# A change to a kernel

A Trainium2 kernel in raw Bass. Each change is traced through the code before it is run; then its result is given, and at the end why.

## The kernel

This version passes the check below. Parts that the changes do not touch are left out, as marked.

~~~python
from contextlib import ExitStack
import concourse.bass as bass
from concourse import mybir
P = 128
F32 = mybir.dt.float32
F32R = mybir.dt.float32r
ALU = mybir.AluOpType
ACT = mybir.ActivationFunctionType
AX = mybir.AxisListType
EPS = 1e-5
def flamingo_gated_block(
    nc: bass.Bass,
    x: bass.AP,
    ctx_in: bass.AP,
    g_xattn: bass.AP,
    g_ffn: bass.AP,
    Wq: bass.AP,
    bq: bass.AP,
    Wkv: bass.AP,
    bkv: bass.AP,
    Wo: bass.AP,
    bo: bass.AP,
# ... lines 23 to 29 left out
):
    B, L, D = x.shape
    M, C = ctx_in.shape[1:]
    ROUNDS, _, E = Wg.shape
    F = W1.shape[2]
    H = 16
    DH = D // H
    SCALE = float(DH) ** -0.5
    HQ = 32 // DH
    NQ = P // 32
    VW = DH + 2
    HS = 3
    PT = -(-H * M // P)
    N = B * L
    CH = 512
    NC = N // CH
    TC = CH // P
    NF = F // P
    BG = B // TC
    STEPS = ROUNDS * NC
    HM = HQ * M
    GATE_OPS = 11
    assert L == P and D == P and H == HQ * NQ and N % CH == 0 and F == NF * P and B % TC == 0
    tiles = [min(P, H * M - P * c) for c in range(PT)]
    head0 = [min(P * c // M, H - HS) for c in range(PT)]
    assert all((P * c + n - 1) // M < h + HS for c, (n, h) in enumerate(zip(tiles, head0)))
    TG = [(0, 4), (4, 8), (8, PT)]
    PVS = [(0, 3), (3, 6), (6, 8), (8, PT)]
    assert M <= P and C <= P and TC * M <= CH and F == CH and NF == 4 and STEPS == B
    with ExitStack() as stack:
        def sb(name, shape, dt=F32):
            return stack.enter_context(nc.sbuf_tensor(name, shape, dt))
        def sem(name):
            return stack.enter_context(nc.semaphore(name))
        ps = stack.enter_context(nc.psum_tensor("ps", [P, 8, CH], F32))
        ident = sb("ident", [P, P])
        head_at = sb("head_at", [P, NQ, HQ])
        head_mask = sb("head_mask", [P, HQ])
        before = sb("before", [P, E, E])
        after = sb("after", [P, E, E])
# ... lines 70 to 72 left out
        NCOL = E * NF + E + 2
# ... lines 74 to 102 left out
        xn = sb("xn", [P, B, D])
# ... lines 104 to 108 left out
        k_hi = sb("k_hi", [P, 2, HQ * M], F32R)
        k_lo = sb("k_lo", [P, 2, HQ * M], F32R)
        row_head = sb("row_head", [P, PT, H])
        v_st = sb("v_st", [P, 2, PT, HS * VW])
        shifted = sb("shifted", [P, NQ, HM])
        prob = sb("prob", [P, H * M])
        probT = sb("probT", [P, PT, L])
        mx = sb("mx", [P, H])
        rden = sb("rden", [P, H])
        o_n = sb("o_n", [P, D])
        oT_sb = sb("oT_sb", [P, L])
        cur = sb("cur", [P, N])
        xnT = cur
        lga = sb("lga", [P, TC, E])
        lg = sb("lg", [P, TC, E])
        beat_ge = sb("beat_ge", [P, TC, E, E])
        beat_gt = sb("beat_gt", [P, TC, E, E])
# ... lines 126 to 129 left out
        th = sb("th", [P, TC, E])
        wgt = sb("wgt", [P, TC, E])
        cw = sb("cw", [P, TC, E])
        out_sb = xn
        attention = ExitStack()
        def early(name, shape, dt=F32):
            return attention.enter_context(nc.sbuf_tensor(name, shape, dt))
        pick_f = early("pick_f", [M, H + 1, M])
        pick = early("pick", [M, (H + 1) * M], F32R)
        vaug = early("vaug", [M, B, H, VW])
        v_hi = early("v_hi", [M, B, H, VW], F32R)
        v_lo = early("v_lo", [M, B, H, VW], F32R)
        v_blk = early("v_blk", [P, PT, B, HS * VW])
        ctx_sb = early("ctx_sb", [M, B, C])
        ctxT = early("ctxT", [C, B * M])
        attention.close()
        contrib = sb("contrib", [P, 2, CH])
        cwb_sb = sb("cwb_sb", [P, 2, CH])
        x_lo = sb("x_lo", [P, CH], F32R)
# ... lines 149 to 163 left out
        cols_ready = sem("cols_ready")
        headmask_ready = sem("headmask_ready")
        tg_ready = sem("tg_ready")
        ones_ready = sem("ones_ready")
        bn_step = sem("bn_step")
        mv_ready = sem("mv_ready")
        veps_ready = sem("veps_ready")
# ... lines 171 to 177 left out
        v_stage = sem("v_stage")
        v_split = sem("v_split")
# ... lines 180 to 188 left out
        exp_done = sem("exp_done")
        pt_done = sem("pt_done")
        pt_moved = sem("pt_moved")
        pv_done = sem("pv_done")
        rden_done = sem("rden_done")
        on_done = sem("on_done")
        oT_done = sem("oT_done")
        oT_moved = sem("oT_moved")
        wo_done = sem("wo_done")
        x1_done = sem("x1_done")
        st_done = sem("st_done")
# ... lines 200 to 219 left out
        fin_done = sem("fin_done")
        SC = 0
        TB = 4
        OB = ps[:, 6, 0:H * VW]
        OT = ps[:, 7, 0:L]
        AO = ps[:, 7, L:L + D]
        YB = 4
        CWB = ps[:, 6, :]
        LG = ps[:, 7, 0:TC * ROUNDS * 2 * E]
        LG_N = ROUNDS * 2 * E
        WS = E * F // B
        J_W, J_CTX, J_K, J_V = 0, 1, 1 + BG, 1 + 2 * BG
        J_XN, J_Q = 1 + 3 * BG, 1 + 4 * BG
        J_VF = 1 + 5 * BG
        JOBS = J_VF + PT
        on_dve = [J_V <= j < J_XN or J_VF <= j for j in range(JOBS)]
        NG = len(TG)
        def moved(eng, j):
            n = sum(d == on_dve[j] for d in on_dve[:j + 1])
            eng.wait_ge(pre_dve if on_dve[j] else pre_act, n)
        def bank(j):
            return ps[:, j % 8, :]
        COLS = bank(J_CTX)[:, TC * M:TC * M + NCOL]
        x_v = x.rearrange("b l d -> l b d")
# ... lines 244 to 248 left out
        def _(sp):
            sp.dma_start(wq_in[:, :], Wq).then_inc(wproj_ld, 16)
            sp.dma_start(wk_in[:, :], kv_v[0].rearrange("h d c -> h d c")).then_inc(wproj_ld, 16)
            sp.dma_start(wv_in[:, :], kv_v[1].rearrange("h d c -> h d c")).then_inc(wproj_ld, 16)
            sp.dma_start(wo_in[:, :], Wo).then_inc(wproj_ld, 16)
            for c in range(BG):
                sp.dma_start(x_sb[:, TC * c:TC * c + TC, :],
                             x_v[:, TC * c:TC * c + TC, :]).then_inc(x_in[c], 16)
            sp.dma_start(wg_in[:, :, :], Wg.rearrange("r h e -> h r e")).then_inc(moe_ld, 16)
            sp.dma_start(w1_in[:, :].rearrange("h (e f) -> h e f", e=E),
                         W1.rearrange("e h f -> h e f")).then_inc(moe_ld, 16)
            sp.dma_start(w2_in[:, :].rearrange("p (e k h) -> p e k h", e=E, k=NF),
                         W2.rearrange("e (k p) h -> p e k h", p=P)).then_inc(moe_ld, 16)
            for c in range(NC):
                sp.wait_ge(fin_done, c + 1)
                sp.dma_start(out_v[:, TC * c:TC * c + TC, :],
                             out_sb[:, TC * c:TC * c + TC, :]).then_inc(out_st, 16)
            sp.wait_ge(out_st, 16 * NC)
        @block.gpsimd
        def _(pool):
# ... lines 269 to 296 left out
            def rstd_of(n):
                pool.wait_ge(mv_ready, B * n)
                nc.gpsimd.tensor_scalar(veps[:, :], mv[:, :, 1], EPS, None, ALU.add).then_inc(veps_ready, 1)
                pool.wait_ge(veps_ready, n)
                nc.gpsimd.tensor_tensor(rstd[:, :], veps[:, :], minus_half[:, :], ALU.pow).then_inc(rstd_ready, 1)
            rstd_of(1)
            headm = head_mask[:, :].unsqueeze(2).to_broadcast([P, HQ, M])
            def stage_k(b, s, first=False):
                if not first:
                    pool.wait_ge(scores_done, 2 * b - 2)
                pool.wait_ge(k_stage, 3 * b)
                kb = kT[:, bass.ds(b * M, M)].unsqueeze(1).to_broadcast([P, HQ, M])
                nc.gpsimd.tensor_tensor(k_f[:, :, :], kb, headm, ALU.mult).then_inc(k_stage, 1)
                nc.gpsimd.tensor_tensor(k_hi[:, s, :].rearrange("p (h m) -> p h m", m=M), kb, headm,
                                        ALU.mult).then_inc(k_stage, 1)
                pool.wait_ge(k_stage, 3 * b + 2)
                nc.gpsimd.tensor_tensor(k_lo[:, s, :], k_f[:, :, :].rearrange("p h m -> p (h m)"), k_hi[:, s, :].bitcast(F32),
                                        ALU.subtract).then_inc(k_stage, 1)
            def stage_v(b, s):
                pool.wait_ge(pv_done, NG * b)
                nc.gpsimd.tensor_copy(v_st[:, s, :, :], v_blk[:, :, bass.ds(b, 1), :]
                                      .rearrange("p c b v -> p c (b v)")).then_inc(v_stage, 1)
            def split_w(b):
                s = bass.ds(b * WS, WS)
                pool.wait_ge(w_hi, 2 * b + 2)
                nc.gpsimd.tensor_tensor(w1_lo[:, s], w1_in[:, s], w1_hi[:, s].bitcast(F32),
                                        ALU.subtract).then_inc(w_split, 1)
                nc.gpsimd.tensor_tensor(w2_lo[:, s], w2_in[:, s], w2_hi[:, s].bitcast(F32),
                                        ALU.subtract).then_inc(w_split, 1)
            pool.wait_ge(headmask_ready, 1)
            moved(pool, J_K + BG - 1)
            stage_k(0, 0, first=True)
# ... lines 329 to 331 left out
            nc.gpsimd.tensor_scalar(bo_row[:, :], bo_row[:, :], tgates[:, 0:1], None,
                                    ALU.mult).then_inc(xres_step, 1)
            pool.wait_ge(xres_step, 1)
            for c in range(BG):
                pool.wait_ge(x_in[c], 16)
            nc.gpsimd.tensor_tensor(xres[:, :, :], x_sb[:, :, :],
                                    bo_row[:, :].unsqueeze(1).to_broadcast([P, B, D]),
                                    ALU.add).then_inc(xres_step, 1)
            pool.wait_ge(moe_ld, 16 * 3)
            moved(pool, JOBS - 1)
            def stage(b, s, last=False):
                stage_v(b, s)
                split_w(b)
                if not last:
                    stage_k(b + 2, s)
# ... lines 347 to 354 left out
            UNITS = STEPS * E
# ... lines 356 to 363 left out
        def _(act):
# ... lines 365 to 408 left out
            def move_pt(b, g):
                first, end = TG[g]
                act.wait_ge(pt_done, NG * b + g + 1)
                act.wait_ge(pv_done, NG * b + g + 1)
                nc.scalar.activation(probT[:, first:end, :], ps[:, TB + g % 2, 0:(end - first) * L]
                                     .rearrange("p (c l) -> p c l", l=L), ACT.Copy).then_inc(pt_moved, 1)
            def move_oT(b):
                act.wait_ge(oT_done, b + 1)
                nc.scalar.activation(oT_sb[:, :], OT, ACT.Copy).then_inc(oT_moved, 1)
            def split_w(b):
                w = bass.ds(b * WS, WS)
                nc.scalar.activation(w1_hi[:, w], w1_in[:, w], ACT.Copy).then_inc(w_hi, 1)
                nc.scalar.activation(w2_hi[:, w], w2_in[:, w], ACT.Copy).then_inc(w_hi, 1)
            def exponentials(b, half, first=False):
                cols = slice(half * 2 * HM, (half + 1) * 2 * HM)
                act.wait_ge(sub_done, 2 * b + half + 1)
                if not first:
                    act.wait_ge(pt_done, NG * b)
                nc.scalar.activation(prob[:, cols], shifted[:, :, :].rearrange("p q n -> p (q n)")[:, cols],
                                     ACT.Exp, scale=SCALE).then_inc(exp_done, 1)
            def stage_q(b, s, first=False):
                if not first:
                    act.wait_ge(scores_done, 2 * b - 2)
                for q in range(NQ):
                    rows = slice(32 * q, 32 * q + 32)
                    t = nc.scalar.activation(q_hi[rows, s, q, :], qT[rows, bass.ds(b * L, L)], ACT.Copy)
                t.then_inc(q_hi_done, 1)
            def attend(b, s, first=False, scores=True, queries=True):
                if queries:
                    stage_q(b + 2, s)
                split_w(b)
                for g in range(NG):
                    move_pt(b, g)
                if not first:
                    move_oT(b - 1)
                if scores:
                    exponentials(b + 1, 0)
                    exponentials(b + 1, 1)
            moved(act, J_Q + BG - 1)
            act.wait_ge(q_zero, 2)
            stage_q(0, 0, first=True)
            stage_q(1, 1, first=True)
            act.wait_ge(moe_ld, 16 * 3)
            exponentials(0, 0, first=True)
            exponentials(0, 1, first=True)
            attend(0, 0, first=True)
            attend(1, 1)
            with act.Fori(1, B // 2 - 1) as j:
                attend(2 * j, 0)
                attend(2 * j + 1, 1)
            attend(B - 2, 0, queries=False)
            attend(B - 1, 1, scores=False, queries=False)
            move_oT(B - 1)
            for c in range(NC):
                act.wait_ge(curT_done, c + 1)
                nc.scalar.activation(cur[:, CH * c:CH * (c + 1)], ps[:, 4 + c, :], ACT.Copy).then_inc(cur_ready, TC)
            def gelu(n, e, k):
                act.wait_ge(w1_done, n + 1)
                act.wait_ge(lo_done, n + 1)
                nc.scalar.activation(g_sb[:, k, :], ps[:, k, :], ACT.Gelu_apprx_tanh,
                                     bias=b1_c[:, e * NF + k:e * NF + k + 1]).then_inc(gelu_done, 1)
            def high(n, u, e, k):
                act.wait_ge(gelu_done, n + NF + 1)
                act.wait_ge(y_done, u + 1)
                nc.scalar.activation(h_hi[:, e % 2, k, :], g_sb[:, k, :], ACT.Copy).then_inc(hi_act, 1)
            def hidden(u, e, gate=None):
                n = u * NF
                gelu(n, e, 0)
                gelu(n + 1, e, 1)
                high(n + 1, u, e, 1)
                if gate is not None:
                    act.wait_ge(gate_step, GATE_OPS * (gate + 1))
                    nc.scalar.activation(th[:, :, :], half_d[:, :, :], ACT.Tanh).then_inc(th_done, 1)
                gelu(n + 2, e, 2)
                gelu(n + 3, e, 3)
                high(n + 3, u, e, 3)
            def move_cwb(u, e):
                act.wait_ge(cwb_done, u + 1)
                act.wait_ge(y_read, u + 1)
                nc.scalar.activation(cwb_sb[:, e % 2, :], CWB, ACT.Copy).then_inc(cwb_moved, 1)
# ... lines 489 to 500 left out
        def _(dve):
            dve.sem_inc(lo_done, NF)
            dve.sem_inc(y_read, 2)
            nc.vector.memset(vaug[:, :, :, DH:VW], 1.0).then_inc(ones_ready, 1)
            nc.vector.memset(v_blk[:, PT - 1, :, :], 0.0).then_inc(ones_ready, 1)
            def aggregate():
                for b in range(B):
                    last = nc.vector.bn_aggr(mv[:, b, :], stats[:, b, :])
                    last.then_inc(mv_ready, 1)
            def normalise(src, n):
                dve.wait_ge(rstd_ready, n)
                for b in range(B):
                    nc.vector.tensor_scalar(xn[:, b, :], src[:, b, :], mv[:, b, 0:1], rstd[:, b:b + 1],
                                            ALU.subtract, ALU.mult).then_inc(xn_ready, 1)
            nc.vector.memset(q_hi[:, :, :, :].bitcast(F32), 0.0).then_inc(q_zero, 1)
            nc.vector.memset(q_lo[:, :, :, :].bitcast(F32), 0.0).then_inc(q_zero, 1)
            def stage_q(b, s):
                dve.wait_ge(q_hi_done, b + 1)
                for q in range(NQ):
                    rows = slice(32 * q, 32 * q + 32)
                    t = nc.vector.tensor_tensor(q_lo[rows, s, q, :], qT[rows, bass.ds(b * L, L)],
                                                q_hi[rows, s, q, :].bitcast(F32), ALU.subtract)
                t.then_inc(q_lo_done, 1)
# ... lines 524 to 530 left out
            nc.vector.tensor_reduce(head_mask[:, :], head_at[:, :, :].rearrange("p q h -> p h q"), AX.X,
                                    ALU.add).then_inc(headmask_ready, 1)
            dve.wait_ge(small_ld, 16 * 3)
            normalise(x_sb, 1)
            for c in range(BG):
                dve.wait_ge(pre_mm, J_V + c + 1)
                nc.vector.tensor_tensor(
                    vaug[:, TC * c:TC * (c + 1), :, 0:DH],
                    bank(J_V + c)[0:M, :].rearrange("m (b h d) -> m b h d", b=TC, h=H),
                    bv_row[0:M, :].rearrange("m (h d) -> m h d", h=H).unsqueeze(1).to_broadcast([M, TC, H, DH]),
                    ALU.add).then_inc(pre_dve, 1)
            dve.wait_ge(ones_ready, 2)
            dve.wait_ge(pre_dve, BG)
            nc.vector.tensor_copy(v_hi[:, :, :, :], vaug[:, :, :, :]).then_inc(v_split, 1)
            dve.wait_ge(v_split, 1)
            nc.vector.tensor_tensor(v_lo[:, :, :, :], vaug[:, :, :, :], v_hi[:, :, :, :].bitcast(F32),
                                    ALU.subtract).then_inc(v_split, 1)
            for c in range(PT):
                n, h = tiles[c], head0[c]
                dve.wait_ge(pre_mm, J_VF + c + 1)
                nc.vector.tensor_tensor(
                    v_blk[0:n, c, :, :].rearrange("p b (h v) -> p b h v", v=VW),
                    bank(J_VF + c)[0:n, 0:B * HS * VW].rearrange("p (b h v) -> p b h v", b=B, v=VW),
                    row_head[0:n, c, h:h + HS].unsqueeze(1).unsqueeze(3).to_broadcast([n, B, HS, VW]),
                    ALU.mult).then_inc(pre_dve, 1)
            moved(dve, J_Q + BG - 1)
            dve.wait_ge(q_zero, 2)
# ... lines 558 to 562 left out
            nc.vector.tensor_tensor(wg_s[:, :, 1, :], wg_in[:, :, :], wg_s[:, :, 0, :].bitcast(F32),
                                    ALU.subtract).then_inc(wg_split, 1)
            mx_v = mx[:, :].rearrange("p (q h) -> p q h", q=NQ)
            o_v = OB.rearrange("p (h v) -> p h v", v=VW)
            def shift(b, half, first=False):
                two = slice(2 * half, 2 * half + 2)
                scores = ps[:, SC + 2 * half:SC + 2 * half + 2, 0:HM].rearrange("p q (h m) -> p q h m", m=M)
                dve.wait_ge(scores_done, 2 * b + half + 1)
                nc.vector.tensor_reduce(mx_v[:, two, :], scores, AX.X, ALU.max).then_inc(mx_done, 1)
                dve.wait_ge(mx_done, 2 * b + half + 1)
                if not first:
                    dve.wait_ge(exp_done, 2 * b + half - 1)
                nc.vector.tensor_tensor(shifted[:, two, :].rearrange("p q (h m) -> p q h m", m=M), scores,
                                        mx_v[:, two, :].unsqueeze(3).to_broadcast([P, 2, HQ, M]),
                                        ALU.subtract).then_inc(sub_done, 1)
            def normalise_o(b):
                dve.wait_ge(pv_done, NG * b + 2 * NG)
                nc.vector.reciprocal(rden[:, :], o_v[:, :, DH]).then_inc(rden_done, 1)
                dve.wait_ge(rden_done, b + 1)
                nc.vector.tensor_tensor(o_n[:, :].rearrange("p (h d) -> p h d", h=H), o_v[:, :, 0:DH],
                                        rden[:, :].unsqueeze(2).to_broadcast([P, H, DH]),
                                        ALU.mult).then_inc(on_done, 1)
            def add_residual(b):
                row = bass.ds(b * D, D)
                dve.wait_ge(wo_done, b + 1)
                nc.vector.scalar_tensor_tensor(out=x1_sb[:, :, :].rearrange("p b d -> p (b d)")[:, row], in0=AO,
                                               scalar=tgates[:, 0:1],
                                               in1=xres[:, :, :].rearrange("p b d -> p (b d)")[:, row],
                                               op0=ALU.mult, op1=ALU.add).then_inc(x1_done, 1)
            def attend(b, s, scores=True, queries=True, values=True, residual=True):
                if scores:
                    shift(b + 1, 0)
                if values:
                    normalise_o(b - 1)
                if scores:
                    shift(b + 1, 1)
                if queries:
                    stage_q(b + 2, s)
                if residual:
                    add_residual(b - 2)
# ... lines 603 to 610 left out
                attend(2 * j + 1, 1)
            attend(B - 2, 0, queries=False)
            attend(B - 1, 1, scores=False, queries=False)
            attend(B, 0, scores=False, queries=False)
            add_residual(B - 1)
            dve.wait_ge(x1_done, B)
            for b in range(B):
                nc.vector.bn_stats(stats[:, b, :], x1_sb[:, b, :]).then_inc(bn_step, 1)
# ... lines 619 to 622 left out
            def split_x(i):
                cc = cur[:, bass.ds((i % NC) * CH, CH)]
                dve.wait_ge(cur_ready, TC * i + TC)
                dve.wait_ge(w1_done, E * NF * i)
                nc.vector.tensor_copy(x_hi[:, :], cc).then_inc(x_hi_done, 1)
                dve.wait_ge(x_hi_done, i + 1)
                nc.vector.tensor_tensor(x_lo[:, :], cc, x_hi[:, :].bitcast(F32), ALU.subtract).then_inc(x_split, 1)
            def lo(n, e, k):
                nc.vector.tensor_tensor(h_lo[:, e % 2, k, :], g_sb[:, k, :],
                                        h_hi[:, e % 2, k, :].bitcast(F32), ALU.subtract).then_inc(lo_done, 1)
            def split_hidden(u, e, pair):
                k = 2 * pair
                n = u * NF + k
                dve.wait_ge(gelu_done, n + NF + 1)
                dve.wait_ge(y_done, u + 1)
                nc.vector.tensor_copy(h_hi[:, e % 2, k, :], g_sb[:, k, :]).then_inc(hi_dve, 1)
                dve.wait_ge(hi_dve, 2 * u + pair + 1)
                lo(n, e, k)
                dve.wait_ge(hi_act, 2 * u + pair + 1)
                lo(n + 1, e, k + 1)
            def share(u, e):
                dve.wait_ge(y_done, u + 3)
                dve.wait_ge(cwb_moved, u + 2)
                dve.wait_ge(cur_ready, B + u - 1)
                nc.vector.scalar_tensor_tensor(out=contrib[:, e % 2, :], in0=ps[:, YB + e % 2, :],
                                               scalar=b2_c[:, e:e + 1], in1=cwb_sb[:, e % 2, :],
                                               op0=ALU.add, op1=ALU.mult).then_inc(y_read, 1)
            def router(i):
                t = [GATE_OPS * i]
                def step(ins):
                    t[0] = t[0] + 1
                    ins.then_inc(gate_step, 1)
                def settle():
                    dve.wait_ge(gate_step, t[0])
# ... lines 657 to 687 left out
            def weights(i):
                dve.wait_ge(th_done, i + 1)
                nc.vector.tensor_scalar(wgt[:, :, :], th[:, :, :], 0.5, 0.5, ALU.mult,
                                        ALU.add).then_inc(wgt_done, 1)
                dve.wait_ge(wgt_done, i + 1)
                dve.wait_ge(cwb_moved, E * i + 1)
                nc.vector.scalar_tensor_tensor(out=cw[:, :, :], in0=rank[:, :, :], scalar=2.0,
                                               in1=wgt[:, :, :], op0=ALU.is_lt, op1=ALU.mult).then_inc(cw_ready, 1)
            def unit(i, e, last=False):
                u = i * E + e
                if e == E - 1 and not last:
                    router(i + 1)
                if not (last and e == E - 1):
                    split_hidden(u + 1, (e + 1) % E, 0)
                    if e == E - 2 and not last:
                        split_x(i + 1)
                    split_hidden(u + 1, (e + 1) % E, 1)
                if e == E - 1 and not last:
                    weights(i + 1)
                share(u, e)
# ... lines 708 to 724 left out
        def _(pe):
# ... lines 726 to 766 left out
            for c in range(BG):
                j = J_Q + c
                moved(pe, j - 8)
                moved(pe, J_XN + c)
                mm(bank(j), wT[:, 0, :], xnT[:, CH * c:CH * (c + 1)], start=True, stop=True).then_inc(pre_mm, 1)
            pe.wait_ge(v_split, 2)
            pe.wait_ge(pick_ready, 1)
            for c in range(PT):
                j = J_VF + c
                n, h = tiles[c], slice(head0[c], head0[c] + HS)
                moved(pe, j - 8)
                for m, v in enumerate((v_hi, v_lo)):
                    t = mm(bank(j)[0:n, 0:B * HS * VW].rearrange("p (b x) -> p b x", b=B), pick[:, P * c:P * c + n],
                           v[:, :, h, :].rearrange("m b h v -> m b (h v)"), start=m == 0, stop=m == 1)
                t.then_inc(pre_mm, 1)
            def scores(b, s, q, first=False):
                if q == 0:
                    pe.wait_ge(q_lo_done, b + 1)
                    pe.wait_ge(k_stage, 3 * b + 3)
                if q % 2 == 0 and not first:
                    pe.wait_ge(sub_done, 2 * b - 1 + q // 2)
                passes = ((q_hi, k_hi), (q_hi, k_lo), (q_lo, k_hi))
                for n, (qs, ks) in enumerate(passes):
                    t = mm(ps[:, SC + q, 0:HM], qs[:, s, q, :], ks[:, s, :], start=n == 0, stop=n == len(passes) - 1)
                if q % 2 == 1:
                    t.then_inc(scores_done, 1)
            def transpose_probs(b, g):
                pe.wait_ge(exp_done, 2 * b + (1 if TG[g][1] * P <= 2 * HM else 2))
                pe.wait_ge(pt_moved, NG * b + NG + (1 if g == 2 else 0))
                for k, c in enumerate(range(*TG[g])):
                    t = tr(ps[0:tiles[c], TB + g % 2, k * L:(k + 1) * L], prob[:, P * c:P * c + tiles[c]], ident[:, :])
                t.then_inc(pt_done, 1)
            def weigh_values(b, s, first, end):
                if first == 0:
                    pe.wait_ge(v_stage, b + 1)
                    pe.wait_ge(on_done, b)
                for c in range(first, end):
                    for g, tg in enumerate(TG):
                        if c == tg[0]:
                            pe.wait_ge(pt_moved, NG * b + g + NG + 1)
                    n, h = tiles[c], head0[c]
                    t = mm(OB[:, h * VW:(h + HS) * VW], probT[0:n, c, :], v_st[0:n, s, c, :],
                           start=c == 0, stop=c == PT - 1, skip_group_check=True)
                    if any(c == tg[1] - 1 for tg in TG):
                        t.then_inc(pv_done, 1)
            def transpose_o(b, first=False):
                pe.wait_ge(on_done, b + 1)
                if not first:
                    pe.wait_ge(x1_done, b)
                tr(OT, o_n[:, :], ident[:, :]).then_inc(oT_done, 1)
            def project_o(b):
                pe.wait_ge(oT_moved, b + 1)
                mm(AO, oT_sb[:, :], wT[:, 3, :], start=True, stop=True).then_inc(wo_done, 1)
            def attend(b, s, logits=True, values=True, project=True, probs=True):
                for q in range(NQ):
                    if logits:
                        scores(b + 1, 1 - s, q)
                    if q == 1 and project:
                        project_o(b - 2)
                    if values:
                        weigh_values(b - 1, 1 - s, *PVS[q])
                if probs:
                    for g in range(NG):
                        transpose_probs(b, g)
                if values:
                    transpose_o(b - 1, first=not project)
            moved(pe, JOBS - 1)
            for q in range(NQ):
                scores(0, 0, q, first=True)
# ... lines 836 to 840 left out
            attend(B - 2, 0)
            attend(B - 1, 1, logits=False)
            attend(B, 0, logits=False, probs=False)
            project_o(B - 1)
            pe.wait_ge(x1_done, B)
            for b in range(B):
                pe.wait_ge(xn_ready, B + b + 1)
# ... lines 848 to 850 left out
            def logits(i):
                pe.wait_ge(x_split, i + 1)
                pe.wait_ge(gate_step, GATE_OPS * i)
                for t in range(TC):
                    o = LG[:, t * LG_N:(t + 1) * LG_N]
                    wg = wg_s[:, :, :, :].rearrange("p r s e -> p (r s e)")
                    mm(o, x_hi[:, t * P:(t + 1) * P], wg, start=True, stop=False)
                    m = mm(o, x_lo[:, t * P:(t + 1) * P], wg, start=False, stop=True)
                m.then_inc(logits_done, 1)
            def up(u, e):
                for k in range(NF):
                    n = u * NF + k
                    w = slice(e * F + k * P, e * F + (k + 1) * P)
                    pe.wait_ge(gelu_done, n + 1)
                    mm(ps[:, k, :], w1_hi[:, w], x_hi[:, :], start=True, stop=False)
                    mm(ps[:, k, :], w1_hi[:, w], x_lo[:, :], start=False, stop=False)
                    mm(ps[:, k, :], w1_lo[:, w], x_hi[:, :], start=False, stop=True).then_inc(w1_done, 1)
            def spread(u, i, e):
                if e == 0:
                    pe.wait_ge(cw_ready, i + 1)
                pe.wait_ge(cwb_moved, u + 1)
                for t in range(TC):
                    m = tr(CWB[:, t * P:(t + 1) * P], cw[:, t, e:e + 1].to_broadcast([P, P]), ident[:, :])
                m.then_inc(cwb_done, 1)
            def down(u, e):
                pe.wait_ge(y_read, u + 1)
                yb = ps[:, YB + e % 2, :]
                for k in range(NF):
                    w = slice((e * NF + k) * D, (e * NF + k + 1) * D)
                    pe.wait_ge(lo_done, u * NF + k + NF + 1)
                    hh, hl = h_hi[:, e % 2, k, :], h_lo[:, e % 2, k, :]
                    mm(yb, w2_hi[:, w], hh, start=k == 0, stop=False)
                    mm(yb, w2_hi[:, w], hl, start=False, stop=False)
                    m = mm(yb, w2_lo[:, w], hh, start=False, stop=k == NF - 1)
                m.then_inc(y_done, 1)
# ... lines 886 to 910 left out
_INS = ["x", "ctx_768", "g_xattn", "g_ffn", "L0_xattn_Wq", "L0_xattn_bq", "L0_xattn_Wkv", "L0_xattn_bkv",
        "L0_xattn_Wo", "L0_xattn_bo", "L0_ffn_Wg", "L0_ffn_bg", "L0_ffn_W1", "L0_ffn_b1", "L0_ffn_W2", "L0_ffn_b2"]
def kernel(**inputs):
# ... lines 914 to 919 left out
    for name in _INS:
        a = _np.ascontiguousarray(inputs[name])
        arrays[f"in_{name}_dram"] = a
        args.append(nc.dram_tensor(f"in_{name}_dram", a.shape, _mybir.dt.from_np(a.dtype), kind="ExternalInput").ap())
    x = inputs["x"]
    args.append(nc.dram_tensor("out_0_dram", x.shape, _mybir.dt.float32, kind="ExternalOutput").ap())
# ... lines 926 to 929 left out
~~~

## The check

Each version is built for the chip and then run in the instruction-level simulator with its race detector on. The run must end, and the outputs must be finite and agree with the reference within bounds. A version can fail by a data race, a semaphore race, a deadlock, NaN or inf, wrong values, a read of memory that it has not written, or a refusal by the build. The simulator fills memory that was never written with NaN and refuses most reads of bytes that still belong to an earlier tile.

## Change 1, to the kernel above

~~~diff
--- before.py
+++ after.py
@@ -37,9 +37,9 @@
     SCALE = float(DH) ** -0.5
     HQ = 32 // DH
     NQ = P // 32
-    VW = DH + 2
-    HS = 3
     PT = -(-H * M // P)
+    HS = 4
+    H2 = 2 * P // M
     N = B * L
     CH = 512
     NC = N // CH
@@ -51,8 +51,11 @@
     GATE_OPS = 11
     assert L == P and D == P and H == HQ * NQ and N % CH == 0 and F == NF * P and B % TC == 0
     tiles = [min(P, H * M - P * c) for c in range(PT)]
-    head0 = [min(P * c // M, H - HS) for c in range(PT)]
-    assert all((P * c + n - 1) // M < h + HS for c, (n, h) in enumerate(zip(tiles, head0)))
+    head0 = [H2 * (c // 2) + c % 2 for c in range(PT)]
+    heads = [min(HS, H - h) for h in head0]
+    assert PT % 2 == 0 and all(h <= P * c // M and (P * c + n - 1) // M < h + k
+                               for c, (n, h, k) in enumerate(zip(tiles, head0, heads)))
+    VS = 2 * P + H2 * DH
     TG = [(0, 4), (4, 8), (8, PT)]
     PVS = [(0, 3), (3, 6), (6, 8), (8, PT)]
     assert M <= P and C <= P and TC * M <= CH and F == CH and NF == 4 and STEPS == B
@@ -109,16 +112,30 @@
         k_hi = sb("k_hi", [P, 2, HQ * M], F32R)
         k_lo = sb("k_lo", [P, 2, HQ * M], F32R)
         row_head = sb("row_head", [P, PT, H])
-        v_st = sb("v_st", [P, 2, PT, HS * VW])
+        v_st = sb("v_st", [P, 2, (PT + 2) * P])
         shifted = sb("shifted", [P, NQ, HM])
         prob = sb("prob", [P, H * M])
         probT = sb("probT", [P, PT, L])
         mx = sb("mx", [P, H])
-        rden = sb("rden", [P, H])
-        o_n = sb("o_n", [P, D])
+        den = sb("den", [P, H])
+        rden = sb("rden", [P, D])
+        rT_sb = sb("rT_sb", [P, L])
         oT_sb = sb("oT_sb", [P, L])
         cur = sb("cur", [P, N])
         xnT = cur
+        out_sb = xn
+        attention = ExitStack()
+        def early(name, shape, dt=F32):
+            return attention.enter_context(nc.sbuf_tensor(name, shape, dt))
+        pick_f = early("pick_f", [M, H + 1, M])
+        pick = early("pick", [M, (H + 1) * M], F32R)
+        v_sb = early("v_sb", [M, B, H, DH])
+        v_hi = early("v_hi", [M, B, H, DH], F32R)
+        v_lo = early("v_lo", [M, B, H, DH], F32R)
+        v_blk = early("v_blk", [P, PT, B, HS * DH])
+        ctx_sb = early("ctx_sb", [M, B, C])
+        ctxT = early("ctxT", [C, B * M])
+        attention.close()
         lga = sb("lga", [P, TC, E])
         lg = sb("lg", [P, TC, E])
         beat_ge = sb("beat_ge", [P, TC, E, E])
@@ -130,19 +147,6 @@
         th = sb("th", [P, TC, E])
         wgt = sb("wgt", [P, TC, E])
         cw = sb("cw", [P, TC, E])
-        out_sb = xn
-        attention = ExitStack()
-        def early(name, shape, dt=F32):
-            return attention.enter_context(nc.sbuf_tensor(name, shape, dt))
-        pick_f = early("pick_f", [M, H + 1, M])
-        pick = early("pick", [M, (H + 1) * M], F32R)
-        vaug = early("vaug", [M, B, H, VW])
-        v_hi = early("v_hi", [M, B, H, VW], F32R)
-        v_lo = early("v_lo", [M, B, H, VW], F32R)
-        v_blk = early("v_blk", [P, PT, B, HS * VW])
-        ctx_sb = early("ctx_sb", [M, B, C])
-        ctxT = early("ctxT", [C, B * M])
-        attention.close()
         contrib = sb("contrib", [P, 2, CH])
         cwb_sb = sb("cwb_sb", [P, 2, CH])
         x_lo = sb("x_lo", [P, CH], F32R)
@@ -164,7 +168,7 @@
         cols_ready = sem("cols_ready")
         headmask_ready = sem("headmask_ready")
         tg_ready = sem("tg_ready")
-        ones_ready = sem("ones_ready")
+        fill_done = sem("fill_done")
         bn_step = sem("bn_step")
         mv_ready = sem("mv_ready")
         veps_ready = sem("veps_ready")
@@ -190,10 +194,11 @@
         pt_done = sem("pt_done")
         pt_moved = sem("pt_moved")
         pv_done = sem("pv_done")
+        den_done = sem("den_done")
         rden_done = sem("rden_done")
-        on_done = sem("on_done")
-        oT_done = sem("oT_done")
-        oT_moved = sem("oT_moved")
+        rT_done = sem("rT_done")
+        rT_moved = sem("rT_moved")
+        oT_ready = sem("oT_ready")
         wo_done = sem("wo_done")
         x1_done = sem("x1_done")
         st_done = sem("st_done")
@@ -220,8 +225,8 @@
         fin_done = sem("fin_done")
         SC = 0
         TB = 4
-        OB = ps[:, 6, 0:H * VW]
-        OT = ps[:, 7, 0:L]
+        OT = ps[:, 6, 0:L]
+        RT = ps[:, 7, 0:L]
         AO = ps[:, 7, L:L + D]
         YB = 4
         CWB = ps[:, 6, :]
@@ -237,6 +242,8 @@
         def moved(eng, j):
             n = sum(d == on_dve[j] for d in on_dve[:j + 1])
             eng.wait_ge(pre_dve if on_dve[j] else pre_act, n)
+        def slot(c):
+            return c % 2 * (PT // 2) + c // 2
         def bank(j):
             return ps[:, j % 8, :]
         COLS = bank(J_CTX)[:, TC * M:TC * M + NCOL]
@@ -314,8 +321,12 @@
                                         ALU.subtract).then_inc(k_stage, 1)
             def stage_v(b, s):
                 pool.wait_ge(pv_done, NG * b)
-                nc.gpsimd.tensor_copy(v_st[:, s, :, :], v_blk[:, :, bass.ds(b, 1), :]
-                                      .rearrange("p c b v -> p c (b v)")).then_inc(v_stage, 1)
+                for odd in range(2):
+                    at = odd * (P + DH)
+                    nc.gpsimd.tensor_copy(
+                        v_st[:, s, at:at + PT // 2 * VS].rearrange("p (c w) -> p c w", w=VS)[:, :, 0:HS * DH],
+                        v_blk[:, odd * (PT // 2):(odd + 1) * (PT // 2), bass.ds(b, 1), :]
+                        .rearrange("p c b v -> p c (b v)")).then_inc(v_stage, 1)
             def split_w(b):
                 s = bass.ds(b * WS, WS)
                 pool.wait_ge(w_hi, 2 * b + 2)
@@ -339,6 +350,7 @@
                                     ALU.add).then_inc(xres_step, 1)
             pool.wait_ge(moe_ld, 16 * 3)
             moved(pool, JOBS - 1)
+            pool.wait_ge(fill_done, 2)
             def stage(b, s, last=False):
                 stage_v(b, s)
                 split_w(b)
@@ -412,9 +424,10 @@
                 act.wait_ge(pv_done, NG * b + g + 1)
                 nc.scalar.activation(probT[:, first:end, :], ps[:, TB + g % 2, 0:(end - first) * L]
                                      .rearrange("p (c l) -> p c l", l=L), ACT.Copy).then_inc(pt_moved, 1)
-            def move_oT(b):
-                act.wait_ge(oT_done, b + 1)
-                nc.scalar.activation(oT_sb[:, :], OT, ACT.Copy).then_inc(oT_moved, 1)
+            def move_rT(b):
+                act.wait_ge(rT_done, b + 1)
+                act.wait_ge(oT_ready, b)
+                nc.scalar.activation(rT_sb[:, :], RT, ACT.Copy).then_inc(rT_moved, 1)
             def split_w(b):
                 w = bass.ds(b * WS, WS)
                 nc.scalar.activation(w1_hi[:, w], w1_in[:, w], ACT.Copy).then_inc(w_hi, 1)
@@ -424,6 +437,7 @@
                 act.wait_ge(sub_done, 2 * b + half + 1)
                 if not first:
                     act.wait_ge(pt_done, NG * b)
+                    act.wait_ge(den_done, b)
                 nc.scalar.activation(prob[:, cols], shifted[:, :, :].rearrange("p q n -> p (q n)")[:, cols],
                                      ACT.Exp, scale=SCALE).then_inc(exp_done, 1)
             def stage_q(b, s, first=False):
@@ -433,17 +447,16 @@
                     rows = slice(32 * q, 32 * q + 32)
                     t = nc.scalar.activation(q_hi[rows, s, q, :], qT[rows, bass.ds(b * L, L)], ACT.Copy)
                 t.then_inc(q_hi_done, 1)
-            def attend(b, s, first=False, scores=True, queries=True):
+            def attend(b, s, scores=True, queries=True):
                 if queries:
                     stage_q(b + 2, s)
                 split_w(b)
                 for g in range(NG):
                     move_pt(b, g)
-                if not first:
-                    move_oT(b - 1)
                 if scores:
                     exponentials(b + 1, 0)
                     exponentials(b + 1, 1)
+                move_rT(b)
             moved(act, J_Q + BG - 1)
             act.wait_ge(q_zero, 2)
             stage_q(0, 0, first=True)
@@ -451,14 +464,13 @@
             act.wait_ge(moe_ld, 16 * 3)
             exponentials(0, 0, first=True)
             exponentials(0, 1, first=True)
-            attend(0, 0, first=True)
+            attend(0, 0)
             attend(1, 1)
             with act.Fori(1, B // 2 - 1) as j:
                 attend(2 * j, 0)
                 attend(2 * j + 1, 1)
             attend(B - 2, 0, queries=False)
             attend(B - 1, 1, scores=False, queries=False)
-            move_oT(B - 1)
             for c in range(NC):
                 act.wait_ge(curT_done, c + 1)
                 nc.scalar.activation(cur[:, CH * c:CH * (c + 1)], ps[:, 4 + c, :], ACT.Copy).then_inc(cur_ready, TC)
@@ -501,8 +513,8 @@
         def _(dve):
             dve.sem_inc(lo_done, NF)
             dve.sem_inc(y_read, 2)
-            nc.vector.memset(vaug[:, :, :, DH:VW], 1.0).then_inc(ones_ready, 1)
-            nc.vector.memset(v_blk[:, PT - 1, :, :], 0.0).then_inc(ones_ready, 1)
+            nc.vector.memset(v_blk[:, PT - 1, :, :], 0.0).then_inc(fill_done, 1)
+            nc.vector.memset(v_st[:, :, :], 0.0).then_inc(fill_done, 1)
             def aggregate():
                 for b in range(B):
                     last = nc.vector.bn_aggr(mv[:, b, :], stats[:, b, :])
@@ -535,23 +547,23 @@
             for c in range(BG):
                 dve.wait_ge(pre_mm, J_V + c + 1)
                 nc.vector.tensor_tensor(
-                    vaug[:, TC * c:TC * (c + 1), :, 0:DH],
+                    v_sb[:, TC * c:TC * (c + 1), :, :],
                     bank(J_V + c)[0:M, :].rearrange("m (b h d) -> m b h d", b=TC, h=H),
                     bv_row[0:M, :].rearrange("m (h d) -> m h d", h=H).unsqueeze(1).to_broadcast([M, TC, H, DH]),
                     ALU.add).then_inc(pre_dve, 1)
-            dve.wait_ge(ones_ready, 2)
             dve.wait_ge(pre_dve, BG)
-            nc.vector.tensor_copy(v_hi[:, :, :, :], vaug[:, :, :, :]).then_inc(v_split, 1)
+            nc.vector.tensor_copy(v_hi[:, :, :, :], v_sb[:, :, :, :]).then_inc(v_split, 1)
             dve.wait_ge(v_split, 1)
-            nc.vector.tensor_tensor(v_lo[:, :, :, :], vaug[:, :, :, :], v_hi[:, :, :, :].bitcast(F32),
+            nc.vector.tensor_tensor(v_lo[:, :, :, :], v_sb[:, :, :, :], v_hi[:, :, :, :].bitcast(F32),
                                     ALU.subtract).then_inc(v_split, 1)
+            dve.wait_ge(fill_done, 1)
             for c in range(PT):
-                n, h = tiles[c], head0[c]
+                n, h, k = tiles[c], head0[c], heads[c]
                 dve.wait_ge(pre_mm, J_VF + c + 1)
                 nc.vector.tensor_tensor(
-                    v_blk[0:n, c, :, :].rearrange("p b (h v) -> p b h v", v=VW),
-                    bank(J_VF + c)[0:n, 0:B * HS * VW].rearrange("p (b h v) -> p b h v", b=B, v=VW),
-                    row_head[0:n, c, h:h + HS].unsqueeze(1).unsqueeze(3).to_broadcast([n, B, HS, VW]),
+                    v_blk[0:n, slot(c), :, 0:k * DH].rearrange("p b (h v) -> p b h v", v=DH),
+                    bank(J_VF + c)[0:n, 0:B * k * DH].rearrange("p (b h v) -> p b h v", b=B, v=DH),
+                    row_head[0:n, c, h:h + k].unsqueeze(1).unsqueeze(3).to_broadcast([n, B, k, DH]),
                     ALU.mult).then_inc(pre_dve, 1)
             moved(dve, J_Q + BG - 1)
             dve.wait_ge(q_zero, 2)
@@ -563,7 +575,6 @@
             nc.vector.tensor_tensor(wg_s[:, :, 1, :], wg_in[:, :, :], wg_s[:, :, 0, :].bitcast(F32),
                                     ALU.subtract).then_inc(wg_split, 1)
             mx_v = mx[:, :].rearrange("p (q h) -> p q h", q=NQ)
-            o_v = OB.rearrange("p (h v) -> p h v", v=VW)
             def shift(b, half, first=False):
                 two = slice(2 * half, 2 * half + 2)
                 scores = ps[:, SC + 2 * half:SC + 2 * half + 2, 0:HM].rearrange("p q (h m) -> p q h m", m=M)
@@ -575,13 +586,19 @@
                 nc.vector.tensor_tensor(shifted[:, two, :].rearrange("p q (h m) -> p q h m", m=M), scores,
                                         mx_v[:, two, :].unsqueeze(3).to_broadcast([P, 2, HQ, M]),
                                         ALU.subtract).then_inc(sub_done, 1)
+            def denominators(b):
+                dve.wait_ge(exp_done, 2 * b + 2)
+                nc.vector.tensor_reduce(den[:, :], prob[:, :].rearrange("p (h m) -> p h m", m=M), AX.X,
+                                        ALU.add).then_inc(den_done, 1)
+                dve.wait_ge(den_done, b + 1)
+                dve.wait_ge(rT_done, b)
+                nc.vector.reciprocal(rden[:, :].rearrange("p (h d) -> p h d", h=H),
+                                     den[:, :].unsqueeze(2).to_broadcast([P, H, DH])).then_inc(rden_done, 1)
             def normalise_o(b):
                 dve.wait_ge(pv_done, NG * b + 2 * NG)
-                nc.vector.reciprocal(rden[:, :], o_v[:, :, DH]).then_inc(rden_done, 1)
-                dve.wait_ge(rden_done, b + 1)
-                nc.vector.tensor_tensor(o_n[:, :].rearrange("p (h d) -> p h d", h=H), o_v[:, :, 0:DH],
-                                        rden[:, :].unsqueeze(2).to_broadcast([P, H, DH]),
-                                        ALU.mult).then_inc(on_done, 1)
+                dve.wait_ge(rT_moved, b + 1)
+                dve.wait_ge(wo_done, b)
+                nc.vector.tensor_tensor(oT_sb[:, :], OT, rT_sb[:, :], ALU.mult).then_inc(oT_ready, 1)
             def add_residual(b):
                 row = bass.ds(b * D, D)
                 dve.wait_ge(wo_done, b + 1)
@@ -589,13 +606,15 @@
                                                scalar=tgates[:, 0:1],
                                                in1=xres[:, :, :].rearrange("p b d -> p (b d)")[:, row],
                                                op0=ALU.mult, op1=ALU.add).then_inc(x1_done, 1)
-            def attend(b, s, scores=True, queries=True, values=True, residual=True):
+            def attend(b, s, scores=True, queries=True, values=True, residual=True, sums=True):
                 if scores:
                     shift(b + 1, 0)
+                if sums:
+                    denominators(b)
+                if scores:
+                    shift(b + 1, 1)
                 if values:
                     normalise_o(b - 1)
-                if scores:
-                    shift(b + 1, 1)
                 if queries:
                     stage_q(b + 2, s)
                 if residual:
@@ -611,7 +630,7 @@
                 attend(2 * j + 1, 1)
             attend(B - 2, 0, queries=False)
             attend(B - 1, 1, scores=False, queries=False)
-            attend(B, 0, scores=False, queries=False)
+            attend(B, 0, scores=False, queries=False, sums=False)
             add_residual(B - 1)
             dve.wait_ge(x1_done, B)
             for b in range(B):
@@ -773,10 +792,10 @@
             pe.wait_ge(pick_ready, 1)
             for c in range(PT):
                 j = J_VF + c
-                n, h = tiles[c], slice(head0[c], head0[c] + HS)
+                n, h = tiles[c], slice(head0[c], head0[c] + heads[c])
                 moved(pe, j - 8)
                 for m, v in enumerate((v_hi, v_lo)):
-                    t = mm(bank(j)[0:n, 0:B * HS * VW].rearrange("p (b x) -> p b x", b=B), pick[:, P * c:P * c + n],
+                    t = mm(bank(j)[0:n, 0:B * heads[c] * DH].rearrange("p (b x) -> p b x", b=B), pick[:, P * c:P * c + n],
                            v[:, :, h, :].rearrange("m b h v -> m b (h v)"), start=m == 0, stop=m == 1)
                 t.then_inc(pre_mm, 1)
             def scores(b, s, q, first=False):
@@ -798,38 +817,40 @@
                 t.then_inc(pt_done, 1)
             def weigh_values(b, s, first, end):
                 if first == 0:
-                    pe.wait_ge(v_stage, b + 1)
-                    pe.wait_ge(on_done, b)
+                    pe.wait_ge(v_stage, 2 * b + 2)
+                    pe.wait_ge(oT_ready, b)
                 for c in range(first, end):
                     for g, tg in enumerate(TG):
                         if c == tg[0]:
                             pe.wait_ge(pt_moved, NG * b + g + NG + 1)
-                    n, h = tiles[c], head0[c]
-                    t = mm(OB[:, h * VW:(h + HS) * VW], probT[0:n, c, :], v_st[0:n, s, c, :],
-                           start=c == 0, stop=c == PT - 1, skip_group_check=True)
+                    n = tiles[c]
+                    t = mm(OT, v_st[0:n, s, c * P:(c + 1) * P], probT[0:n, c, :], start=c == 0, stop=c == PT - 1)
                     if any(c == tg[1] - 1 for tg in TG):
                         t.then_inc(pv_done, 1)
-            def transpose_o(b, first=False):
-                pe.wait_ge(on_done, b + 1)
+            def transpose_rden(b, first=False):
+                pe.wait_ge(rden_done, b + 1)
                 if not first:
+                    pe.wait_ge(x1_done, b - 1)
+                    pe.wait_ge(rT_moved, b)
+                tr(RT, rden[:, :], ident[:, :]).then_inc(rT_done, 1)
+            def project_o(b, last=False):
+                pe.wait_ge(oT_ready, b + 1)
+                pe.wait_ge(rT_moved, b + (1 if last else 2))
+                if last:
                     pe.wait_ge(x1_done, b)
-                tr(OT, o_n[:, :], ident[:, :]).then_inc(oT_done, 1)
-            def project_o(b):
-                pe.wait_ge(oT_moved, b + 1)
                 mm(AO, oT_sb[:, :], wT[:, 3, :], start=True, stop=True).then_inc(wo_done, 1)
             def attend(b, s, logits=True, values=True, project=True, probs=True):
                 for q in range(NQ):
                     if logits:
                         scores(b + 1, 1 - s, q)
-                    if q == 1 and project:
+                    if q == 2 and project:
                         project_o(b - 2)
                     if values:
                         weigh_values(b - 1, 1 - s, *PVS[q])
                 if probs:
                     for g in range(NG):
                         transpose_probs(b, g)
-                if values:
-                    transpose_o(b - 1, first=not project)
+                    transpose_rden(b, first=not project)
             moved(pe, JOBS - 1)
             for q in range(NQ):
                 scores(0, 0, q, first=True)
@@ -841,7 +862,7 @@
             attend(B - 2, 0)
             attend(B - 1, 1, logits=False)
             attend(B, 0, logits=False, probs=False)
-            project_o(B - 1)
+            project_o(B - 1, last=True)
             pe.wait_ge(x1_done, B)
             for b in range(B):
                 pe.wait_ge(xn_ready, B + b + 1)
~~~

### Trace

**Step 1. Hunks in order.**
- Constants: `VW` removed, `HS = 4`, `H2 = 2*P//M`, new `head0`, `heads`, `VS`.
- SBUF: `v_st` becomes `[P,2,(PT+2)*P]`; `den`, wide `rden` and `rT_sb` are new; `o_n` goes; the `early` stack opens before `lga`.
- Semaphores: `fill_done`, `den_done`, `rT_done`, `rT_moved`, `oT_ready` replace `ones_ready`, `on_done`, `oT_done`, `oT_moved`.
- PSUM: `OT` is bank 6, `RT` and `AO` share bank 7. `slot(c)` is new.
- Pool: two copies per `stage_v`, and a wait on `fill_done`.
- ACT: `move_rT` at the end of `attend`; `exponentials` also waits on `den_done`.
- DVE: memsets changed, value jobs use `heads`, `denominators` added, `normalise_o` rewritten, `attend` reordered.
- PE: value matmul is transposed, `transpose_rden` is added, `project_o` moves to q == 2.

**Step 2. Shapes.** M is not printed. The slices in `TG` give each group at most 4 tiles, so PT is 9 to 12, and the new assert wants it even. M = 77 is taken as a worked example: PT = 10, H2 = 3, last tile 80 rows. `head0` = 0,1,3,4,6,7,9,10,12,13 and `heads` is 4 except 3 for c = 9. First heads P*c//M = 0,1,3,4,6,8,9,11,13,14 are not below `head0`. Last heads 1,3,4,6,8,9,11,13,14,15 are below 4,5,7,8,10,11,13,14,16,16. The assert holds. At B = 16 (old width 30B fits a bank only to 17) the new width is 32B = 512 fp32, exactly one bank, legal for one matmul.

**Step 3. Does the packed copy land on the right columns?** Matmul c reads `v_st[..., c*P:(c+1)*P]`, so its values must sit at 128c + 8*head0. For c = 2i that is 256i + 24i = 280i, and VS = 280. For c = 2i+1 it is 280i + 136, and `at = P + DH` = 136. The odd slice ends at 136 + 1400 = 1536 = (PT+2)*P, in bounds. Tile 9 starts at 1256; three heads end at 1280, and the fourth's 8 columns fall in block 10, never read. `slot(9)` = 9 = PT-1, whose fourth head and rows 80 up are zero from the memset. Other slots have all 128 rows and 32 columns written. The remaining columns of `v_st` are zero from the memset, so no product sees NaN.

**Step 4. Who orders the fills?** DVE issues both memsets first; `fill_done` ≥ 1 precedes the `v_blk` writes, and DVE is a strict FIFO, so the first increment belongs to the `v_blk` memset. Pool waits for 2 before `stage_v(0)`. `stage_v(b)` waits `pv_done` ≥ 3b; the count starts at 3, as `normalise_o(b)` waiting for 3b+6 implies, so b-2 has finished with that slot. Each stage adds 2 to `v_stage`, and PE waits for 2b+2: both halves.

**Step 5. Moved allocations.** `lga` through `cw` now overlap `pick_f`. Printed writers of these small tensors run in the MoE phase, after `x1_done` reaches B. Pool's last `v_blk` read feeds `v_stage`, PE, `pv_done`, then DVE, so the reuse follows it. Lines 126 to 129 of the allocations are left out and are not judged. `v_st` grows by 9888 bytes at PT = 10, while values shrink and the small tensors share space; the total cannot be formed because the big allocations are unseen.

**Step 6. OT in bank 6.** The output is [128 (h d), L] from lhsT `[n,128]` and rhs `[n,L]`. Start is at c = 0 over the same region as every later tile, and no other group uses bank 6, so dropping `skip_group_check` leaves an ordinary single group. By the Trainium skill's PSUM page the zero region is one bank per quadrant written, so groups in banks 0-3 and 7 do not disturb it. `normalise_o` reads one PSUM and one SBUF input, legal. PE refills OT only after `oT_ready` ≥ b.

**Step 7. Can bank 7 see two engines?** The PSUM page makes even two reads of one bank and quadrant a collision.
- `transpose_rden(b)` waits `x1_done` ≥ b-1, so `add_residual(b-2)` has read AO.
- `project_o(b-2)`, in `attend(b)`, waits `rT_moved` ≥ b, so ACT has left RT(b-1), and RT(b) is not issued until later on PE.
- `add_residual(b-1)` needs `wo_done` b, whose `project_o(b-1)` waited for RT(b) to be moved. ACT and DVE reads never overlap.
- At the end, `project_o(B-1, last=True)` waits `rT_moved` B and `x1_done` B-1.

**Step 8. First trips: is RT(1) written before ACT reads RT(0)?** `attend(1)` must have `project` off, since `project_o(-1)` would be meaningless, so `first=True` skips the wait `rT_moved` ≥ 1. `rden_done` ≥ 2 does not help: it needs `exponentials(1,1)`, which ACT issues before `move_rT(0)`. But PE has just run `transpose_probs(1,2)`, waiting `pt_moved` ≥ 3+3+1 = 7. With the starting 3 and three moves of b = 0, the seventh is `move_pt(1,0)`, which ACT issues after `move_rT(0)`. ACT is strict FIFO, so RT(0) has been read. The missing wait is covered.

**Step 9. SBUF reuse.** `prob` is overwritten by `exponentials(b+1)` after `pt_done` 3(b+1) and `den_done` b+1. `rden` waits `rT_done` b. `den` to `rden` is fenced by `den_done`. `rT_sb` waits `oT_ready` b; `oT_sb` waits `wo_done` b. RT[d,l] matches OT[d,l], and `oT_sb` as lhsT gives [L,D] as before.

**Step 10. Middle trip, cycles.** PE `attend(b)` needs `oT_ready` b-1 and `rT_moved` b, both from trip b-1. DVE `shift(b+1,0)` and `denominators(b)` need q0/q1 scores and `exp_done` 2b+2, already given by ACT's trip b-1. `shift(b+1,1)` needs q3 scores; before those PE passes `project_o(b-2)`, which asks nothing from DVE trip b. Then `normalise_o(b-1)` gets `pv_done`, `rT_moved` b and `wo_done` b-1. `add_residual(b-2)` gives `x1_done` b-1; `transpose_rden(b)` follows, then `move_rT(b)` with `oT_ready` b. ACT's exponentials need only PE's probability transposes and DVE's shifts. No cycle appears.

**Step 11. Last trips.** DVE `attend(B-1)` keeps `sums`, so `rden_done` reaches B; `attend(B)` turns it off. ACT `attend(B-1)` runs `move_rT(B-1)`, giving `rT_moved` B, which `project_o(B-2)` and `project_o(B-1)` need. `normalise_o(B-1)` waits `wo_done` B-1, from `project_o(B-2)` at q2 of `attend(B)`. Counts agree.

**Step 12. Weighing.** No fault was found. Residual risk lies in the unseen space total and hidden allocations. The riskiest access is the RT(1) write in bank 7 with its wait skipped, closed by `pe.wait_ge(pt_moved, NG * b + NG + (1 if g == 2 else 0))`. The forecast is that the version should pass.

Verdict before the run: it passes the check (chance of passing: 84 in 100).

### Result

The version passed the check.

## Why change 1 passed

A near version failed with a data race:

~~~text
PsumBankConflict: PSUM bank conflict (core 0): PE WRITE(ps) and the earlier DVE READ(ps) both use PSUM bank 7, partitions 0-31, and nothing orders them: the earlier instruction is DVE instruction #262 and engine PE is only synchronized with DVE instructions through #261.
[cut]
~~~

From that version to this one:

~~~diff
--- before.py
+++ after.py
@@ -837,4 +837,6 @@
                 pe.wait_ge(oT_ready, b + 1)
                 pe.wait_ge(rT_moved, b + (1 if last else 2))
+                if last:
+                    pe.wait_ge(x1_done, b)
                 mm(AO, oT_sb[:, :], wT[:, 3, :], start=True, stop=True).then_inc(wo_done, 1)
             def attend(b, s, logits=True, values=True, project=True, probs=True):
~~~

The easiest place to break was the final projection into `AO`, bank 7. In the normal trips `transpose_rden(b)` waits `x1_done` ≥ b-1, so `add_residual(b-2)` has finished reading `AO` before the next trip's `project_o(b-1)` writes it. The closing `attend(B, 0, logits=False, probs=False)` has no `transpose_rden`. The wait of `project_o(B-1)` for `oT_ready` ≥ B is met by `normalise_o(B-1)`, and DVE issues that before `add_residual(B-2)`. `rT_moved` ≥ B comes from ACT and says nothing about this read.

The line that keeps it right is `pe.wait_ge(x1_done, b)` under `if last:`, which with b = B-1 waits for `add_residual(B-2)`. The near version lacked exactly that. Its message has a PE write against an earlier DVE read in bank 7, with PE synchronized only through #261 while the read is #262. Those are likely `normalise_o(B-1)` and `add_residual(B-2)`; the message does not name them.

The deciding rule is the Trainium skill's, on its PSUM page: two engines must not access one bank and quadrant at once, even at disjoint columns. The message enforces it as an ordering requirement. That the near version would collide on a chip was not run.

The trace in hindsight. The forecast was right. Step 7 decided it: "`project_o(B-1, last=True)` waits `rT_moved` B and `x1_done` B-1". It did not say that the last `attend` drops the usual `x1_done` wait, and step 12 ranked the RT(1) write as riskier.

Step 6 has one false statement: "no other group uses bank 6". `CWB = ps[:, 6, :]` uses it later, and `bank(j)` uses it earlier when j % 8 is 6; only within the attention phase is `OT` alone there.

Step 10 has another: "ACT's exponentials need only PE's probability transposes and DVE's shifts". The change adds `act.wait_ge(den_done, b)`, so `exponentials(b+1)` also needs `denominators(b)`, as steps 1 and 9 say. No cycle follows, because `denominators(b)` waits only for `exp_done` 2b+2 and `rT_done` b, both from trip b-1, and for its own `den_done`.

Steps 4 and 8 rested on starting counts of 3 whose increments are left out, and step 8 on an unprinted `attend(1)` call. Steps 2 and 3 took M = 77 as an example and step 2 took B = 16. The pass settles the open space total for the build.

To carry over. When a loop is pipelined and its last trip switches parts off, check which waits vanish with them. Here, dropping `transpose_rden` also dropped the `x1_done` wait that protected the shared bank 7 for the next `project_o`.
